# A change to a kernel

A Trainium2 kernel in raw Bass. Each change is traced through the code before it is run; then its result is given, and at the end why.

## The inputs

From the reference program:

~~~python
kernel_name = 'mk_early_fusion_embed_d1_tok_img768_r4_630dcc'
~~~

The reference program's inputs, by name, type and shape:

~~~text
x: float32 [16, 3, 128, 128]
x_txt: int32 [16, 128]
L0_tok_ln_weight: float32 [3840]
L0_tok_ln_bias: float32 [3840]
L0_tok_proj_weight: float32 [192, 3840]
L0_tok_proj_bias: float32 [192]
L0_txt_wte: float32 [50257, 192]
L0_txt_W_proj: float32 [512, 192]
L0_txt_ln_w: float32 [192]
L0_txt_ln_b: float32 [192]
L0_txt_W_val: float32 [512, 192]
L0_txt_W_out: float32 [192, 512]
L0_txt_trace0: float32 [8, 64, 64]
L0_attn_qkv_w: float32 [576, 192]
L0_attn_proj_w: float32 [192, 192]
L0_attn_proj_b: float32 [192]
L0_attn_rand_matrix: float32 [12, 16, 32]
L0_ffn_weight_t: int8 [192, 192]
L0_ffn_bias: float32 [192]
~~~

## The kernel

This version passes the check below. Parts that the changes do not touch are left out, as marked.

~~~python
from contextlib import ExitStack
import concourse.bass as bass
from concourse import mybir
ALU = mybir.AluOpType
ACT = mybir.ActivationFunctionType
AX = mybir.AxisListType
F32 = mybir.dt.float32
BF16 = mybir.dt.bfloat16
I32 = mybir.dt.int32
I8 = mybir.dt.int8
B, CH, IMG = 16, 3, 128
PATCH = 16
NW = IMG // PATCH
WIN = PATCH + 2
ROWS = CH * WIN
PIX = ROWS * WIN
PCH = -(-PIX // 128)
PK = PATCH * PATCH * 5 * CH
SEQ = 128
SPB = 8
TT = SEQ // SPB
D = 192
DA, DB = 128, D - 128
NHT, DT = 8, 64
HT = NHT * DT
NH, DH, M = 12, 16, 32
G = 3
HG = NH // G
GD, GM = HG * DH, HG * M
GO = GD + HG
NP = NW * NW
KB = PK // 8
ZB = PATCH // 2 * CH * WIN
TOK = NP + SEQ
PAIRS = B // 2
PT = 2 * TOK
EPS = 1e-5
ATT_EPS = 1e-12
ACT_SCALE = 0.02
EFF_SCALE = 0.02 * 0.01
LR, DECAY = 0.1, 0.99
MAGIC = 1.5 * 2.0 ** 23
def early_fusion_embed(nc, x, x_txt, ln_weight, ln_bias, proj_weight, proj_bias, wte, W_proj, ln_w, ln_b,
                       W_val, W_out, trace0, qkv_w, att_proj_w, att_proj_b, rand_matrix, ffn_w, ffn_b, out):
    with ExitStack() as ctx:
        def sb(name, shape, dt=F32):
            return ctx.enter_context(nc.sbuf_tensor(name, shape, dt))
        def sem(name):
            return ctx.enter_context(nc.semaphore(name))
        bank = [ctx.enter_context(nc.psum_tensor(f"bank{i}", [128, 512], F32)) for i in range(8)]
        ident = sb("ident", [128, 128])
        identb = sb("identb", [128, 128], BF16)
# ... lines 53 to 76 left out
        H = rows[:, 0:PAIRS * 3 * D].rearrange("p (t d) -> p t d", d=D)
# ... lines 78 to 94 left out
        mult = sb("mult", [128, PIX])
# ... lines 96 to 106 left out
        def cut(parts, cols):
            lo = at[0]
            at[0] += cols
            return arena[0:parts, lo:at[0]]
# ... lines 111 to 117 left out
        U = cut(128, 4 * D).rearrange("p (j d) -> p j d", j=4)
        assert 2 * PCH * 128 >= PK // 2
        HP = arena[:, 14400 - NW * D:14400].rearrange("p (w d) -> p w d", w=NW)
# ... lines 121 to 135 left out
        hb = cut(128, 3 * D).rearrange("p (t d) -> p t d", t=3)
        st1, mv1 = cut(128, 18).rearrange("p (t s) -> p t s", t=3), cut(128, 6).rearrange("p (t s) -> p t s", t=3)
        st2, mv2 = cut(128, 18).rearrange("p (t s) -> p t s", t=3), cut(128, 6).rearrange("p (t s) -> p t s", t=3)
        ve1, rs1, ve2, rs2 = cut(128, 3), cut(128, 3), cut(128, 3), cut(128, 3)
        assert at[0] <= 14400 - NW * D
        q8 = sb("q8", [128, 3 * D], BF16)
        qT_a, qT_b = sb("qT_a", [DA, PT], BF16), sb("qT_b", [DB, PT], BF16)
        loads = ["idx", "idx2", "pwb", "norm", "nrow", "wqk", "wv", "wo", "wp", "lnt", "wval", "wout",
                 "tr0", "rand", "ffnw", "fbias", "pb", "aob"]
# ... lines 145 to 167 left out
        xc_padded = sem("xc_padded")
        regrouped = [sem(f"regrouped{p}") for p in range(PAIRS)]
        tx_mm, tx_evac = sem("tx_mm"), sem("tx_evac")
        const_ready = sem("const_ready")
        ln1_stats, ln1_mv, ln1_ve, ln1_rstd, xn_ready = (
            sem("ln1_stats"), sem("ln1_mv"), sem("ln1_ve"), sem("ln1_rstd"), sem("xn_ready"))
        ln2_stats, ln2_mv, ln2_ve, ln2_rstd = sem("ln2_stats"), sem("ln2_mv"), sem("ln2_ve"), sem("ln2_rstd")
        xn2_ready, xr_ready, q8_ready, hb_ready = sem("xn2_ready"), sem("xr_ready"), sem("q8_ready"), sem("hb_ready")
        xT_mm, b6_evac, b7_evac = sem("xT_mm"), sem("b6_evac"), sem("b7_evac")
        qk_mm, k_copied, k_squared, q_split = sem("qk_mm"), sem("k_copied"), sem("k_squared"), sem("q_split")
        lg_mm, exp_done = sem("lg_mm"), sem("exp_done")
        v_mm, kv_mm, kvm_ready = sem("v_mm"), sem("kv_mm"), sem("kvm_ready")
        out_mm, rden_ready, o_ready, oT_mm = sem("out_mm"), sem("rden_ready"), sem("o_ready"), sem("oT_mm")
        proj_mm, rows_freed, ct_mm, ffn_mm, stored = (
            sem("proj_mm"), sem("rows_freed"), sem("ct_mm"), sem("ffn_mm"), sem("stored"))
        xp4 = xp[:].rearrange("p (r c) s -> p c r s", c=CH)
        mult4 = mult[:].rearrange("p (r c s) -> p c r s", c=CH, r=WIN)
        mult3 = mult[:].rearrange("p (r s) -> p r s", s=WIN)
        junk3 = junk[:].rearrange("p (r s) -> p r s", s=WIN)
        RINGS = [(0.0, 0, 0), (1.0, 1, 0), (1.0, 0, 1), (3.0, 1, 1), (4.0, 2, 1), (4.0, 1, 2), (5.0, 2, 2)]
        SHIFT = [(0, 0), (0, -1), (0, 1), (-1, 0), (1, 0)]
        def window(t4, dy, dx, rows=PATCH):
            return t4[:, :, 1 + dy:1 + dy + rows, 1 + dx:1 + dx + PATCH]
        def rows_of(col, t):
            lo = (SEQ, 0, 2 * SEQ)[t]
            return col[:, lo:lo + 128]
        def batches():
            yield "wqk", [(wqk[:, g, 0:DA], g * 128) for g in range(G)], wqkT_a[:, :]
            yield "wqk", [(wqk[:, g, DA:D], g * 128) for g in range(G)], wqkT_b[:, :]
            for lo, hi, dst in ((0, DA, wvoT_a), (DA, D, wvoT_b)):
                yield "wvo", [(wv_a[:, lo:hi], 0), (wv_b[:, lo:hi], DA), (wo_a[:, lo:hi], D),
# ... lines 199 to 208 left out
        EARLY = list(batches())
        NE = len(EARLY)
        LATE = [([(wf_a[:, (4 * k + j) * 128:(4 * k + j + 1) * 128], j * DA) for j in range(4)],
# ... lines 212 to 214 left out
        LATE_BANK = (1, 4, 2, 3)
        TEXT_AT = {3: (0, 1), 7: tuple(range(2, PAIRS - 1))}
        def steps(eng, step):
            step(0, (True, False, False))
            step(1, (True, True, False))
            with eng.Fori(2, PAIRS, 1) as s:
                step(s, (True, True, True))
            step(PAIRS, (False, True, True))
            step(PAIRS + 1, (False, False, True))
        def wait_apart(eng, semaphore, count):
            eng.wait_ge(semaphore, count)
            eng.sem_inc(passed, 1)
        def freed(s, on, what):
            if not on[2]:
                return s + 1
            before = 3 * s - 4 if on[1] else 3 * s - 5
            order = ["proj", "v", "ffn"] if on[0] else ["proj", "ffn"]
            return before + order.index(what) + 1
        def freed6(s, on, what):
            if not on[2]:
                return s + 1
            return (2 * s - 2 if on[1] else 2 * s - 3) + ("proj", "v").index(what) + 1
        def rows_bank(n):
            return 2 + 2 * (n % 3) if n < 6 else 6
        def norm_rows(eng, q):
            eng.wait_ge(norm3_ready, q + 1)
            eng.dma_start(nrow[q:6:3, :], norm3[:, q, :, :].rearrange("p v k -> p (v k)")).then_inc(ld["nrow"], 16)
        block = ctx.enter_context(nc.Block())
        @block.sync
        def _(sp):
            def load(dst, src, name):
                sp.dma_start(dst, src).then_inc(ld[name], 16)
            def row(t):
                return t.rearrange("(a k) -> a k", a=1)
            def load_pw(k):
                sl = slice(k * PK // 4, (k + 1) * PK // 4)
                sp.dma_start(pw_a[:, sl], proj_weight[0:DA, sl]).then_inc(ldpwa[k], 16)
            load(idx[:, 0:TT], x_txt.rearrange("b (s t) -> (b s) t", t=TT), "idx")
            load(norm[:, 0, :], ln_weight.rearrange("(p k) -> p k", p=128), "norm")
            sp.wait_ge(idx_zeroed, 1)
            load(idx[0:127, TT:TT + 2], x_txt.rearrange("b (s t) -> (b s) t", t=TT)[1:128, 0:2], "idx2")
            load_pw(0)
            norm_rows(sp, 0)
            norm_rows(sp, 2)
            load_pw(1)
            load(wv_a[:, :], qkv_w[2 * D:2 * D + DA, :], "wv")
# ... lines 261 to 270 left out
            load(wout_b[:, :], W_out[DA:D, :], "wout")
            sp.wait_ge(tr0_zeroed, 1)
            for e in range(2):
                load(tr0[e * DT:(e + 1) * DT, :, e * DT:(e + 1) * DT],
                     trace0.rearrange("(j e) p q -> e p j q", e=2)[e], "tr0")
            for k in range(2):
                load(pw_b[64 * k:64 * k + 64, :], proj_weight[DA:D, k * PK // 2:(k + 1) * PK // 2], "pwb")
            sp.wait_ge(xp_zeroed, 4)
            for h in range(NW):
                y0, y1 = max(PATCH * h - 1, 0), min(PATCH * (h + 1) + 1, IMG)
                r0 = y0 - (PATCH * h - 1)
                for c in range(CH):
                    sp.dma_start(xp4[h * B:(h + 1) * B, c, r0:r0 + y1 - y0, 1:1 + IMG],
                                 x[:, c, y0:y1, :]).then_inc(ldx[h], 16)
            load(pb_a[:, :], proj_bias[0:DA].rearrange("(k a) -> k a", a=1), "pb")
            load(pb_b[:, :], proj_bias[DA:D].rearrange("(k a) -> k a", a=1), "pb")
            for k in range(2):
                load(rnd[k * GD:(k + 1) * GD, :, :], rand_matrix.rearrange("(g h) d m -> (h d) g m", h=HG), "rand")
            load(ffn8_a[:, :], ffn_w[0:DA, :], "ffnw")
            load(ffn8_b[:, :], ffn_w[DA:D, :], "ffnw")
            load(fbias[:, :], row(ffn_b).broadcast_to([128, D]), "fbias")
            load(wvoT_b[DB:DB + 1, D:2 * D], row(att_proj_b), "aob")
            for b in range(B):
                if b == 0:
                    sp.wait_ge(hp_ready, NW)
                lo = (b % 2) * NP
                sp.dma_start(H[lo:lo + NP, 3 * (b // 2), :],
                             HP[b::B, :, :]).then_inc(regrouped[b // 2], 16)
            def step(s, on):
                if on[2]:
                    p = s - 2
                    sp.wait_ge(rows_freed, freed(s, on, "ffn"))
                    sp.dma_start(out[bass.ds(2 * p, 2), 0:NP, :],
                                 H[:, bass.ds(3 * p, 1), :].rearrange("p t d -> p (t d)")).then_inc(stored, 16)
                    sp.dma_start(out[bass.ds(2 * p, 2), NP:TOK, :].rearrange("b n d -> n b d"),
                                 H[:, bass.ds(3 * p + 1, 2), :]).then_inc(stored, 16)
            steps(sp, step)
            sp.wait_ge(stored, 32 * PAIRS)
        @block.scalar
        def _(act):
            act.dma_start(norm[:, 1, :], ln_bias.rearrange("(p k) -> p k", p=128)).then_inc(ld["norm"], 16)
            for k in range(2):
                act.dma_start(wqk[k * GD:(k + 1) * GD, :, :],
                              qkv_w[k * D:(k + 1) * D, :].rearrange("(g p) d -> p g d", p=GD)).then_inc(ld["wqk"], 16)
            norm_rows(act, 1)
            for n, (what, src, dst) in enumerate(EARLY):
                act.wait_ge(wt_mm, n + 1)
                parts, cols = dst.shape
                if what == "tr0":
                    nc.scalar.mul(dst, bank[n % 2][0:parts, 0:cols], DECAY).then_inc(wt_evac, 1)
                else:
                    nc.scalar.copy(dst, bank[n % 2][0:parts, 0:cols]).then_inc(wt_evac, 1)
            act.wait_ge(xhT_zeroed, 2)
            for g in range(TT // 4):
                for k, (dst, parts) in enumerate(((xhT_a, DA), (xhT_b, DB + 1))):
                    act.wait_ge(tt_mm, 2 * g + k + 1)
                    for t in range(4):
                        o = dst[:, :, 1:SEQ + 1].rearrange("p b (s t) -> p b s t", t=TT)[:, :, :, 4 * g + t]
                        i = bank[4 + k][0:parts, t * 128:(t + 1) * 128].rearrange("p (b s) -> p b s", b=B)
                        ins = nc.scalar.copy(o, i)
                    ins.then_inc(tt_evac, 1)
            def chain_copy(n, pairs):
                act.wait_ge(chain_mm, n)
                for dst, src in pairs:
                    ins = nc.scalar.copy(dst, src)
                ins.then_inc(chain_ready, 1)
            act.wait_ge(c_mm, 1)
            nc.scalar.copy(cs_a[:, :], bank[2][:, 0:D])
            nc.scalar.copy(cs_b[:, :], bank[3][0:DB + 1, 0:D]).then_inc(cs_ready, 1)
            chain_copy(1, [(m1_a, bank[2][:, :]), (m1_b, bank[3][0:DB, :])])
            def patch_squares(w):
                act.wait_ge(xc_ready, w + 1)
                if w >= 1:
                    act.wait_ge(pv_ready, w)
                nc.scalar.activation(xsq, xc[:, w % 2, 0:PIX], ACT.Square).then_inc(xsq_ready, 1)
            def patch_evac(w):
                for k in range(2):
                    act.wait_ge(px_mm, 2 * w + k + 1)
                    if w >= 2 and k == 0:
                        act.wait_ge(pm_mm, w - 1)
                    nc.scalar.copy(xcT[:, w % 2, 4 * k:4 * k + 4, :].rearrange("p c n -> p (c n)"),
                                   bank[6 + k][:, :]).then_inc(px_evac, 1)
            patch_evac(0)
            for n, (src, dst) in enumerate(LATE[0:3]):
                act.wait_ge(wt_mm, NE + n + 1)
                nc.scalar.copy(dst, bank[LATE_BANK[n]][:, :].rearrange("p (j d) -> p j d", d=dst.shape[2])).then_inc(wt_evac, 1)
            def text_out(p):
                act.wait_ge(tx_mm, p + 1)
                nc.scalar.copy(H[:, 3 * p + 1:3 * p + 3, :].rearrange("p t d -> p (t d)"),
                               bank[p % 2][:, 0:2 * D]).then_inc(tx_evac, 1)
# ... lines 361 to 371 left out
            def step(s, on):
                def key_features(*tiles):
                    for t in tiles:
                        act.wait_ge(lg_mm, 6 * s - 6 + t + 1)
                        nc.scalar.activation(kf[:, t, :], bank[2 + t % 2][:, 0:G * GM], ACT.Exp).then_inc(exp_done, 1)
                def query_features(*groups):
                    for g in groups:
                        act.wait_ge(lg_mm, 6 * s - 6 + 3 + g + 1)
                        nc.scalar.activation(qf[:, g, :], bank[2 + (3 + g) % 2][:, 0:PT],
                                             ACT.Exp).then_inc(exp_done, 1)
                if on[1]:
                    key_features(0, 1)
                if on[2]:
                    act.wait_ge(oT_mm, 2 * s - 3)
                    nc.scalar.copy(oT_a, bank[6][:, 0:PT]).then_inc(b6_evac, 1)
                    act.wait_ge(oT_mm, 2 * s - 2)
                    nc.scalar.copy(oT_b[0:DB, :], bank[7][0:DB, 0:PT]).then_inc(b7_evac, 1)
                if on[1]:
                    key_features(2)
                    query_features(0)
                if on[0]:
                    act.wait_ge(xT_mm, 2 * s + 1)
                    nc.scalar.copy(xT_a, bank[6][:, 0:PT]).then_inc(b6_evac, 1)
                    act.wait_ge(xT_mm, 2 * s + 2)
                    nc.scalar.copy(xT_b, bank[7][0:DB, 0:PT]).then_inc(b7_evac, 1)
                if on == (True, False, False):
                    text_out(PAIRS - 1)
                if on[1]:
                    query_features(1, 2)
                if on[0]:
                    for g in range(G + 1):
                        if g < G:
                            act.wait_ge(qk_mm, 3 * s + g + 1)
                            z = bank[4 + g % 2]
                            nc.scalar.activation(Sq[GD:128, g, :], z[0:GD, 0:PT], ACT.Square)
                            nc.scalar.copy(Sq[0:GD, g, :], z[0:GD, 0:PT]).then_inc(q_split, 1)
                        if g > 0:
                            act.wait_ge(k_copied, 3 * s + g)
                            nc.scalar.activation(Sk[0:GD, g - 1, :], Sk[GD:128, g - 1, :],
                                                 ACT.Square).then_inc(k_squared, 1)
                    act.wait_ge(v_mm, s + 1)
                    for i in range(2):
                        nc.scalar.copy(vp[i * NP:(i + 1) * NP, :, i, 0:GD],
                                       bank[0][i * NP:(i + 1) * NP, 0:D].rearrange("p (g n) -> p g n", g=G))
                    nc.scalar.copy(vt[:, 0, :, 0:GD], bank[0][:, D:2 * D].rearrange("p (g n) -> p g n", g=G))
                    nc.scalar.copy(vt[:, 1, :, 0:GD],
                                   bank[1][:, 0:D].rearrange("p (g n) -> p g n", g=G)).then_inc(rows_freed, 1)
                if on[2]:
                    act.wait_ge(ct_mm, s - 2 + 1)
                    b7 = bank[7][:, :].bitcast(BF16)
                    nc.scalar.copy(qT_a[:, :], b7[:, 0:PT])
                    nc.scalar.copy(qT_b[:, :], b7[0:DB, PT:2 * PT]).then_inc(b7_evac, 1)
            steps(act, step)
        @block.gpsimd
        def _(pool):
            chain = [0]
            def link(ins):
                chain[0] += 1
                ins.then_inc(pool_done, 1)
                pool.wait_ge(pool_done, chain[0])
            nc.gpsimd.memset(idx[:, TT:TT + 2], 0).then_inc(idx_zeroed, 1)
            link(nc.gpsimd.memset(ident[:, :], 0.0))
            nc.gpsimd.affine_select(out=ident[:, :], in_=ident[:, :], compare_op=ALU.not_equal, fill=1.0, base=0,
                                    pattern=[[-1, 128]], channel_multiplier=1).then_inc(ident_ready, 1)
            link(nc.gpsimd.memset(sel[:, :, :], 1.0))
            flat = sel[:, :, :].rearrange("p a n -> p (a n)")
            nc.gpsimd.affine_select(out=flat[:, 0:192], in_=flat[:, 0:192], compare_op=ALU.is_ge, fill=0.0, base=2,
# ... lines 439 to 441 left out
            for t in range(TT + 2):
# ... lines 443 to 446 left out
                pool.indirect_dma_start(tok[:, t, :], None, wte,
                                        bass.IndirectOffsetOnAxis(idx[:, t:t + 1], 0)).then_inc(ldtok[t], 16)
            nc.gpsimd.memset(half[:, :], -0.5).then_inc(half_ready, 1)
            link(nc.gpsimd.memset(edge[:, :], 1.0))
# ... lines 451 to 454 left out
            for g in range(TT // 4):
                pool.wait_ge(ts_ready, 4 * g + 4)
                sl = slice(4 * g, 4 * g + 4)
                link(nc.gpsimd.tensor_scalar(tve[:, sl], tmv[:, sl, 1], EPS, None, ALU.add))
                nc.gpsimd.tensor_tensor(trs[:, sl], tve[:, sl], half[:, 0:4], ALU.pow).then_inc(tr_ready, 1)
                for n in (2 * g, 2 * g + 1):
# ... lines 461 to 481 left out
            def step(s, on):
                if on[0]:
                    wait_apart(pool, ln1_mv, s + 1)
                    nc.gpsimd.tensor_scalar(ve1, mv1[:, :, 1], EPS, None, ALU.add).then_inc(ln1_ve, 1)
                    pool.wait_ge(ln1_ve, s + 1)
                    nc.gpsimd.tensor_tensor(rs1, ve1, half[:, 0:3], ALU.pow).then_inc(ln1_rstd, 1)
                if on[2]:
                    wait_apart(pool, ln2_mv, s - 1)
                    nc.gpsimd.tensor_scalar(ve2, mv2[:, :, 1], EPS, None, ALU.add).then_inc(ln2_ve, 1)
                    pool.wait_ge(ln2_ve, s - 1)
                    nc.gpsimd.tensor_tensor(rs2, ve2, half[:, 0:3], ALU.pow).then_inc(ln2_rstd, 1)
                    nc.gpsimd.tensor_tensor(hb, H[:, bass.ds(3 * (s - 2), 3), :], fb3, ALU.add).then_inc(hb_ready, 1)
            steps(pool, step)
        @block.vector
        def _(dve):
            chain = [0]
            def link(ins):
                chain[0] += 1
                ins.then_inc(dve_done, 1)
                dve.wait_ge(dve_done, chain[0])
# ... lines 502 to 519 left out
            def weigh(n):
                pw, c, cst = (pw_a, n, cst_a) if n < 8 else (pw_b, n - 8, cst_b)
                if n >= 8:
                    dve.wait_ge(ld["pwb"], 32)
                elif n % 2 == 0:
                    dve.wait_ge(ldpwa[n // 2], 16)
                lo = rows_bank(n)
                p = pw[:, c * KB:(c + 1) * KB]
                dve.wait_ge(bc_mm, n + 1)
                link(nc.vector.tensor_tensor_reduce(junk[:, 0:KB], p, bank[lo + 1][:, 0:KB], 1.0, 0.0,
                                                    ALU.mult, ALU.add, cst[:, 2 + c:3 + c]))
                nc.vector.tensor_tensor(p, p, bank[lo][:, 0:KB], ALU.mult).then_inc(bc_read, 1)
            for n in range(6):
                weigh(n)
            def text_weights():
                dve.wait_ge(ld["wp"], 16)
                dve.wait_ge(ld["lnt"], 32)
                for j in range(4):
                    nc.vector.tensor_tensor_reduce(U[:, j, :], wp[:, j, 0:D], lnbt[:, :], 1.0, 0.0,
                                                   ALU.mult, ALU.add, wp[:, j, D:D + 1])
                    ins = nc.vector.tensor_tensor(wp[:, j, 0:D], wp[:, j, 0:D], lnwt[:, :], ALU.mult)
                ins.then_inc(wp_ready, 1)
            dve.wait_ge(xh_set, 1)
            def text_stats(g):
                for t in range(4 * g, 4 * g + 4):
                    dve.wait_ge(ldtok[t], 16)
                    ins = nc.vector.bn_stats(tst[:, t, :], tok[:, t, :])
                link(ins)
                for t in range(4 * g, 4 * g + 4):
                    nc.vector.bn_aggr(tmv[:, t, :], tst[:, t, :]).then_inc(ts_ready, 1)
            def text_norm(g):
                dve.wait_ge(tr_ready, g + 1)
                dve.wait_ge(ts_ready, 4 * g + 4)
                for t in range(4 * g, 4 * g + 4):
                    ins = nc.vector.tensor_scalar(xh[:, t, 0:D], tok[:, t, :], tmv[:, t, 0:1], trs[:, t:t + 1],
                                                  ALU.subtract, ALU.mult)
                if g == TT // 4 - 1:
                    dve.wait_ge(edge_ready, 1)
                    link(nc.vector.tensor_reduce(inner[:, :], edge[:, :], AX.X, ALU.min))
                    ins = nc.vector.tensor_scalar(xhm[:, :, :], xh[:, TT - 2:TT, :], inner[:, 0:1], None, ALU.mult)
                ins.then_inc(xh_ready, 1)
            def fold(pw, wf4, rows, copies):
                src = pw.rearrange("p (i j s c) -> p s c i j", i=rows, j=PATCH, s=5)
                for n in copies:
                    v = window(wf4, *SHIFT[n], rows)
                    ins = nc.vector.tensor_tensor(v, v, src[:, n], ALU.add)
                    if n < 4:
                        link(ins)
                return ins
            def patch_centre(w):
# ... lines 570 to 580 left out
                nc.vector.tensor_scalar(xc[:, w % 2, 0:PIX].rearrange("p (r s) -> p r s", s=WIN), win,
                                        nmu[:, w:w + 1], None, ALU.add).then_inc(xc_ready, 1)
            wfa4 = wf_a[:, 0:PIX].rearrange("p (r c s) -> p c r s", c=CH, s=WIN)
            wfb4 = wf_b[:, ZB:ZB + PIX].rearrange("p (r c s) -> p c r s", c=CH, s=WIN)
# ... lines 585 to 616 left out
            nc.vector.tensor_scalar(dg_b[DB:128, :], ident[DB:128, DB:128], cst_b[DB:128, 0:1], None,
                                    ALU.mult).then_inc(dg_ready, 1)
            def attention_constants():
                dve.wait_ge(ld["rand"], 32)
# ... lines 621 to 632 left out
                nc.vector.tensor_copy(ffnw_b[:, :], ffn8_b[:, :].bitcast(I8)).then_inc(ffnw_ready, 1)
                nc.vector.tensor_copy(identb[:, :], ident[:, :]).then_inc(ident_ready, 1)
                link(nc.vector.memset(headmask[:, :], 0.0))
                for h in range(HG):
                    ins = nc.vector.memset(headmask[h * M:(h + 1) * M, h * DH:(h + 1) * DH], 1.0)
                link(ins)
            def patch_var(w):
                dve.wait_ge(xsq_ready, w + 1)
                nc.vector.tensor_tensor_reduce(junk[:, :], xsq, mult[:, :], 1.0 / PK, 0.0, ALU.mult, ALU.add,
                                               pvar[:, w:w + 1]).then_inc(pv_ready, 1)
            def patch_out(w):
                dve.wait_ge(pr_ready, w + 1)
                dve.wait_ge(pm_mm, w + 1)
                nc.vector.scalar_tensor_tensor(out=HP[:, w, :], in0=bank[4 + w % 2][:, 0:D], scalar=prs[:, w:w + 1],
                                               in1=cbc[:, :], op0=ALU.mult, op1=ALU.add).then_inc(hp_ready, 1)
            def trace_step():
                dve.wait_ge(tr_zeroed, 1)
                dve.wait_ge(chain_mm, 2)
                dve.wait_ge(wt_evac, NE)
                for e in range(2):
                    lo, hi = e * DT, (e + 1) * DT
                    ins = nc.vector.scalar_tensor_tensor(
                        out=trT[lo:hi, :, lo:hi],
                        in0=bank[0][lo:hi, :].rearrange("p (j q) -> p j q", j=4)[:, :, lo:hi],
                        scalar=LR / (B * (SEQ - 2)), in1=tr0T[lo:hi, :, lo:hi], op0=ALU.mult, op1=ALU.add)
                ins.then_inc(chain_ready, 1)
            dve.wait_ge(wt_mm, NE + 4)
            dve.wait_ge(wt_evac, NE + 3)
            nc.vector.tensor_tensor(wfT[:, :, DA:D], wfT[:, :, DA:D],
                                    bank[LATE_BANK[3]][:, :].rearrange("p (j d) -> p j d", d=DB),
                                    ALU.add).then_inc(wfT_ready, 1)
            dve.wait_ge(cbc_mm, 1)
            nc.vector.tensor_copy(cbc[:, :], bank[5][:, 0:D]).then_inc(cbc_ready, 1)
# ... lines 666 to 681 left out
            def step(s, on):
                if on[0]:
                    if not on[2]:
                        dve.wait_ge(regrouped[s], 32)
                    wait_apart(dve, tx_evac, s + 1)
                    Hs = H[:, bass.ds(3 * s, 3), :]
                    for t in range(3):
                        nc.vector.bn_stats(st1[:, t, :], Hs[:, t, :]).then_inc(ln1_stats, 1)
                    wait_apart(dve, ln1_stats, 3 * s + 3)
                    for t in range(3):
                        ins = nc.vector.bn_aggr(mv1[:, t, :], st1[:, t, :])
                    ins.then_inc(ln1_mv, 1)
                if on[0]:
                    dve.wait_ge(ln1_rstd, s + 1)
                    for t in range(3):
                        ins = nc.vector.tensor_scalar(xn[:, t, :], Hs[:, t, :], mv1[:, t, 0:1], rs1[:, t:t + 1],
                                                      ALU.subtract, ALU.mult)
                    ins.then_inc(xn_ready, 1)
                if on[2]:
                    p = s - 2
                    dve.wait_ge(proj_mm, s - 1)
                    Hp = H[:, bass.ds(3 * p, 3), :]
                    nc.vector.tensor_tensor(Hp[:, 0:2, :], bank[0][:, 0:2 * D].rearrange("p (t d) -> p t d", t=2),
                                            Hp[:, 0:2, :], ALU.add)
                    nc.vector.tensor_tensor(Hp[:, 2, :], bank[1][:, 0:D], Hp[:, 2, :], ALU.add).then_inc(rows_freed, 1)
                    wait_apart(dve, rows_freed, freed(s, on, "proj"))
                    for t in range(3):
                        nc.vector.bn_stats(st2[:, t, :], Hp[:, t, :]).then_inc(ln2_stats, 1)
                    wait_apart(dve, ln2_stats, 3 * s - 3)
                    for t in range(3):
                        ins = nc.vector.bn_aggr(mv2[:, t, :], st2[:, t, :])
                    ins.then_inc(ln2_mv, 1)
                if on[0]:
                    for g in range(G):
                        dve.wait_ge(qk_mm, 3 * s + g + 1)
                        z = bank[4 + g % 2]
                        nc.vector.tensor_copy(Sk[GD:128, g, :], z[GD:128, 0:PT]).then_inc(k_copied, 1)
                def quantise():
                    dve.wait_ge(ln2_rstd, s - 1)
                    for t in range(3):
                        ins = nc.vector.tensor_scalar(xn2[:, t * D:(t + 1) * D], Hp[:, t, :], mv2[:, t, 0:1],
                                                      rs2[:, t:t + 1], ALU.subtract, ALU.mult)
                    ins.then_inc(xn2_ready, 1)
                    dve.wait_ge(xn2_ready, s - 1)
                    nc.vector.tensor_scalar(xn2, xn2, 1.0 / ACT_SCALE, MAGIC, ALU.mult, ALU.add).then_inc(xr_ready, 1)
                    dve.wait_ge(xr_ready, 2 * s - 3)
                    nc.vector.tensor_scalar(xn2, xn2, MAGIC + 127.0, MAGIC - 128.0, ALU.min, ALU.max).then_inc(xr_ready, 1)
                    dve.wait_ge(xr_ready, 2 * s - 2)
                    nc.vector.tensor_scalar(q8[:, :], xn2, MAGIC, None, ALU.subtract).then_inc(q8_ready, 1)
                def mask_products():
                    dve.wait_ge(kv_mm, s)
                    kv = bank[6][:, 0:2 * G * (GD + 1)].rearrange("p (a n) -> p a n", a=2 * G)
                    km = kvm.rearrange("p g i n -> p (g i) n")
                    nc.vector.tensor_tensor(km[:, :, 0:GD], kv[:, :, 0:GD],
                                            headmask[:, :].unsqueeze(1).broadcast_to([128, 2 * G, GD]), ALU.mult)
                    nc.vector.tensor_tensor(km[:, :, GD:GO], kv[:, :, GD:GD + 1].broadcast_to([128, 2 * G, HG]),
                                            headmask[:, ::DH].unsqueeze(1).broadcast_to([128, 2 * G, HG]),
                                            ALU.mult).then_inc(kvm_ready, 1)
                if on[2] and on[0]:
                    quantise()
                if on[1]:
                    mask_products()
                if on[2] and not on[0]:
                    quantise()
                if on[1]:
                    def over_sum(dst, parts, sums, rows):
                        return nc.vector.scalar_tensor_tensor(
                            out=dst.rearrange("p (g h d) -> p g h d", g=G, h=HG),
                            in0=sums.unsqueeze(3).broadcast_to([parts, G, HG, DH]), scalar=1.0 / (ATT_EPS * M),
                            in1=rows[:, :, 0:GD].rearrange("p g (h d) -> p g h d", h=HG), op0=ALU.min, op1=ALU.mult)
                    texts = bank[5][:, 0:2 * G * GO].rearrange("p (t g n) -> p t g n", t=2, g=G)
                    patches = bank[4][:, 0:2 * G * GO].rearrange("p (g i n) -> p g i n", g=G, i=2)
                    dve.wait_ge(out_mm, 2 * s - 1)
                    nc.vector.reciprocal(rden[:, 1:3], texts[:, :, :, GD:GO]).then_inc(rden_ready, 1)
                    dve.wait_ge(out_mm, 2 * s)
                    for i in range(2):
                        own = slice(i * NP, (i + 1) * NP)
                        ins = nc.vector.reciprocal(rden[own, 0], patches[own, :, i, GD:GO])
                    ins.then_inc(rden_ready, 1)
                    dve.wait_ge(rden_ready, 2 * s - 1)
                    for t in (1, 2):
                        over_sum(orow[:, t, :], 128, rden[:, t], texts[:, t - 1])
                    dve.wait_ge(rden_ready, 2 * s)
                    for i in range(2):
                        own = slice(i * NP, (i + 1) * NP)
                        ins = over_sum(orow[own, 0, :], NP, rden[own, 0], patches[own, :, i])
                    ins.then_inc(o_ready, 1)
                if on[2]:
                    dve.wait_ge(ffn_mm, s - 1)
                    dve.wait_ge(hb_ready, s - 1)
                    nc.vector.scalar_tensor_tensor(out=Hp[:, 0:2, :], in0=bank[0][:, 0:2 * D].rearrange("p (t d) -> p t d", t=2),
                                                   scalar=EFF_SCALE, in1=hb[:, 0:2, :], op0=ALU.mult, op1=ALU.add)
                    nc.vector.scalar_tensor_tensor(out=Hp[:, 2, :], in0=bank[1][:, 0:D], scalar=EFF_SCALE,
                                                   in1=hb[:, 2, :], op0=ALU.mult, op1=ALU.add).then_inc(rows_freed, 1)
                if on == (True, True, False):
                    for p in range(2, PAIRS):
                        dve.wait_ge(regrouped[p], 32)
            steps(dve, step)
        @block.tensor
        def _(pe):
            def turn(dst, src, lo=0, idt=ident):
                n = src.shape[0]
                return nc.tensor.transpose(dst, src, idt[lo:lo + n, lo:lo + n])
            def spread(n):
                if n >= 3:
                    pe.wait_ge(bc_read, n - 2 if n < 6 else n)
                c, which = n % 4, (0, 2, 1)[n // 4]
                for k in range(2):
                    ins = nc.tensor.matmul(bank[rows_bank(n) + k][:, 0:KB], sel[:, which, :],
                                           nrow4[:, k, 16 * c:16 * c + 16, :], start=True, stop=True)
                ins.then_inc(bc_mm, 1)
            need = {"wqk": [("wqk", 32)], "wvo": [("wv", 32), ("wo", 32)], "wval": [("wval", 16)],
                    "wout": [("wout", 32)], "tr0": [("tr0", 32)]}
            def early(n):
                what, src, dst = EARLY[n]
                for name, count in need.get(what, []):
                    pe.wait_ge(ld[name], count)
                if what == "wp":
                    pe.wait_ge(wp_ready, 1)
                if n >= 2:
                    pe.wait_ge(wt_evac, n - 1)
                for a, c in src:
                    ins = turn(bank[n % 2][0:a.shape[1], c:c + a.shape[0]], a)
                ins.then_inc(wt_mm, 1)
            pe.wait_ge(ident_ready, 1)
# ... lines 807 to 835 left out
            def text_rows(p):
                if p == 0:
                    pe.wait_ge(chain_ready, 4)
                if p >= 2:
                    pe.wait_ge(tx_evac, p - 1)
                for b in (2 * p, 2 * p + 1):
                    ins = accumulate(bank[p % 2][:, (b % 2) * D:(b % 2 + 1) * D],
                                     [(xhT_a[:, b, 0:SEQ], gs_a[:, :]), (xhT_b[:, b, 0:SEQ], gs_b[:, :])])
                ins.then_inc(tx_mm, 1)
            def patch_turn(w):
                pe.wait_ge(xc_ready, w + 1)
                for k in range(2):
                    if w >= 1:
                        pe.wait_ge(px_evac, 2 * w + k - 1)
                    for c in range(4):
                        j = 4 * k + c
                        ins = turn(bank[6 + k][:, c * 128:(c + 1) * 128], xc[:, w % 2, j * 128:(j + 1) * 128])
                    ins.then_inc(px_mm, 1)
            def patch_mul(w):
                pe.wait_ge(px_evac, 2 * w + 2)
                if w == 0:
                    pe.wait_ge(wfT_ready, 1)
                if w == 1:
                    pe.wait_ge(cbc_ready, 1)
                if w >= 2:
                    pe.wait_ge(hp_ready, w - 1)
                for j in range(PCH):
                    ins = nc.tensor.matmul(bank[4 + w % 2][:, 0:D], xcT[:, w % 2, j, :], wfT[:, j, :],
                                           start=(j == 0), stop=(j == PCH - 1))
                ins.then_inc(pm_mm, 1)
            def accumulate(dst, pairs):
                for n, (a, b) in enumerate(pairs):
                    ins = nc.tensor.matmul(dst, a, b, start=(n == 0), stop=(n == len(pairs) - 1))
                return ins
            def chain_a():
                pe.wait_ge(cs_ready, 1)
                accumulate(bank[2][:, :], [(cs_a[:, 0:DA], wpT_a[:, :]), (cs_b[:, 0:DA], wpT_b[:, :])])
                accumulate(bank[3][0:DB, :], [(cs_a[:, DA:D], wpT_a[:, :]),
                                              (cs_b[:, DA:D], wpT_b[:, :])]).then_inc(chain_mm, 1)
            def chain_b():
                pe.wait_ge(chain_ready, 1)
                pe.wait_ge(wt_evac, NE)
                for j in range(4):
                    sl = slice(j * 128, (j + 1) * 128)
                    ins = accumulate(bank[0][:, sl], [(wvalT_a[:, sl], m1_a[:, sl]), (wvalT_b[:, sl], m1_b[:, sl])])
                ins.then_inc(chain_mm, 1)
            def chain_c():
                pe.wait_ge(chain_ready, 2)
                pe.wait_ge(wfT_ready, 1)
                for j in range(4):
                    ins = accumulate(bank[2 + j // 2][:, (j % 2) * D:(j % 2 + 1) * D], [(trT[:, j, :], woutT[:, j, :])])
                ins.then_inc(chain_mm, 1)
            def chain_d():
                pe.wait_ge(chain_ready, 3)
                pe.wait_ge(wt_evac, NE + 2)
                accumulate(bank[0][:, 0:D], [(wp[:, j, 0:DA], U[:, j, :]) for j in range(4)])
                accumulate(bank[1][0:DB + 1, 0:D],
                           [(wp[:, j, DA:D + 1], U[:, j, :]) for j in range(4)]).then_inc(chain_mm, 1)
# ... lines 894 to 932 left out
            def turn_rows(what, dst_sem):
                for k, (lo, hi) in enumerate(((0, DA), (DA, D))):
                    for t in range(3):
                        ins = turn(rows_of(bank[6 + k][0:hi - lo, :], t), what[:, t, lo:hi])
                    ins.then_inc(dst_sem, 1)
            def step(s, on):
                first = on == (True, False, False)
                second = on == (True, True, False)
                def key_logits(*tiles):
                    for t in tiles:
                        if not (second and t < 2):
                            pe.wait_ge(exp_done, 6 * s - 6 + t - 1)
                        for g in range(G):
                            ins = accumulate(bank[2 + t % 2][:, g * GM:(g + 1) * GM],
                                             [(rows_of(Sk[:, g, :], t), bdk[:, g, :])])
                        ins.then_inc(lg_mm, 1)
                def query_logits(*groups):
                    for g in groups:
                        pe.wait_ge(exp_done, 6 * s - 6 + 3 + g - 1)
                        accumulate(bank[2 + (3 + g) % 2][:, 0:PT], [(bdq[:, g, :], Sq[:, g, :])]).then_inc(lg_mm, 1)
                if on[1]:
                    pe.wait_ge(k_squared, 3 * s)
                    pe.wait_ge(q_split, 3 * s)
                    key_logits(0, 1)
                if on[2]:
                    pe.wait_ge(o_ready, s - 1)
                    pe.wait_ge(kvm_ready, s - 1)
                    pe.wait_ge(b7_evac, freed(s, on, "proj") - 1)
                    turn_rows(orow, oT_mm)
                if on[1]:
                    key_logits(2)
                    query_logits(0)
                if on[2]:
                    pe.wait_ge(b6_evac, freed6(s, on, "proj"))
                    pe.wait_ge(b7_evac, freed(s, on, "proj"))
                    pe.wait_ge(rows_freed, freed(s, on, "proj") - 1)
                    for t in range(3):
                        ins = accumulate(bank[t // 2][:, (t % 2) * D:(t % 2 + 1) * D],
                                         [(rows_of(oT_a, t), wvoT_a[:, D:2 * D]), (rows_of(oT_b, t), wvoT_b[:, D:2 * D])])
                    ins.then_inc(proj_mm, 1)
                if on[0]:
                    pe.wait_ge(xn_ready, s + 1)
                    if not first:
                        pe.wait_ge(b6_evac, freed6(s, on, "v") - 1)
                        pe.wait_ge(b7_evac, freed(s, on, "v") - 1)
                    turn_rows(xn, xT_mm)
                    if first:
                        text_rows(PAIRS - 1)
                if on[1]:
                    query_logits(1, 2)
                if on[0]:
                    pe.wait_ge(b6_evac, freed6(s, on, "v"))
                    pe.wait_ge(b7_evac, freed(s, on, "v"))
                    for g in range(G):
                        if g == 2:
                            pe.wait_ge(k_copied, 3 * s + 1)
                            pe.wait_ge(q_split, 3 * s + 1)
                        sl = slice(g * 128, (g + 1) * 128)
                        accumulate(bank[4 + g % 2][:, 0:PT],
                                   [(wqkT_a[:, sl], xT_a), (wqkT_b[:, sl], xT_b)]).then_inc(qk_mm, 1)
                if on[1]:
                    if second:
                        pe.wait_ge(rows_freed, 1)
                    pe.wait_ge(exp_done, 6 * s - 6 + 3)
                    for g in range(G):
# ... lines 998 to 1001 left out
                            ins = nc.tensor.matmul(bank[6][:, c + i * (GD + 1):c + (i + 1) * (GD + 1)],
                                                   kf[:, 1 + i, f], vt[:, i, g, :], start=False, stop=(i == 1))
                    ins.then_inc(kv_mm, 1)
                if on[0]:
                    if first:
                        pe.wait_ge(tx_evac, PAIRS)
                    else:
                        pe.wait_ge(rows_freed, freed(s, on, "v") - 1)
                    for t in range(3):
                        ins = accumulate(bank[t // 2][:, (t % 2) * D:(t % 2 + 1) * D],
                                         [(rows_of(xT_a, t), wvoT_a[:, 0:D]), (rows_of(xT_b, t), wvoT_b[0:DB, 0:D])])
                    ins.then_inc(v_mm, 1)
                def quantised_rows():
                    pe.wait_ge(q8_ready, s - 1)
                    pe.wait_ge(b7_evac, freed(s, on, "ffn") - 1)
                    b7 = bank[7][:, :].bitcast(BF16)
                    for t in range(3):
                        turn(b7[:, t * 128:(t + 1) * 128], q8[:, t * D:t * D + DA], idt=identb)
                        ins = turn(b7[0:DB, PT + t * 128:PT + (t + 1) * 128], q8[:, t * D + DA:(t + 1) * D], idt=identb)
                    ins.then_inc(ct_mm, 1)
                def attend():
                    pe.wait_ge(kvm_ready, s)
                    pe.wait_ge(exp_done, 6 * s)
                    if on[0]:
                        pe.wait_ge(k_copied, 3 * s + 2)
                        pe.wait_ge(q_split, 3 * s + 2)
                    for t in (1, 2):
                        for g in range(G):
                            ins = accumulate(bank[5][:, ((t - 1) * G + g) * GO:((t - 1) * G + g + 1) * GO],
                                             [(rows_of(qf[:, g, :], t), kvm[:, g, t - 1, :])])
                    ins.then_inc(out_mm, 1)
                    if on[0]:
                        pe.wait_ge(k_copied, 3 * s + 3)
                        pe.wait_ge(q_split, 3 * s + 3)
                    for g in range(G):
                        ins = accumulate(bank[4][:, 2 * g * GO:2 * (g + 1) * GO],
                                         [(rows_of(qf[:, g, :], 0), kvm[:, g].rearrange("p i n -> p (i n)"))])
                    ins.then_inc(out_mm, 1)
                if on[2] and on[0]:
                    quantised_rows()
                if on[1]:
                    attend()
                if on[2] and not on[0]:
                    quantised_rows()
                if on[2]:
                    pe.wait_ge(b7_evac, freed(s, on, "ffn"))
                    pe.wait_ge(rows_freed, freed(s, on, "ffn") - 1)
                    for t in range(3):
                        sl = slice(t * 128, (t + 1) * 128)
                        ins = accumulate(bank[t // 2][:, (t % 2) * D:(t % 2 + 1) * D],
                                         [(qT_a[:, sl], ffnw_a[:, :]), (qT_b[:, sl], ffnw_b[:, :])])
                    ins.then_inc(ffn_mm, 1)
            steps(pe, step)
_INS = ["x", "x_txt", "L0_tok_ln_weight", "L0_tok_ln_bias", "L0_tok_proj_weight", "L0_tok_proj_bias", "L0_txt_wte",
        "L0_txt_W_proj", "L0_txt_ln_w", "L0_txt_ln_b", "L0_txt_W_val", "L0_txt_W_out", "L0_txt_trace0",
        "L0_attn_qkv_w", "L0_attn_proj_w", "L0_attn_proj_b", "L0_attn_rand_matrix", "L0_ffn_weight_t", "L0_ffn_bias"]
_OUT = ((B, TOK, D), "float32")
def kernel(**inputs):
    import numpy as _np
    import concourse.bacc as _bacc
    from concourse import mybir as _mybir
    from concourse.bass_utils import run_bass_kernel_spmd as _run
    nc = _bacc.Bacc("TRN2", target_bir_lowering=False, num_devices=1)
    arrays, args = {}, []
    for name in _INS:
        a = _np.ascontiguousarray(inputs[name])
        if a.dtype == _np.int8:
            a = a.view(_np.int32)
        arrays[f"in_{name}_dram"] = a
        args.append(nc.dram_tensor(f"in_{name}_dram", a.shape, _mybir.dt.from_np(a.dtype), kind="ExternalInput").ap())
    dt = _mybir.dt.from_np(_np.dtype(_OUT[1]))
    args.append(nc.dram_tensor("out_dram", _OUT[0], dt, kind="ExternalOutput").ap())
    early_fusion_embed(nc, *args)
    r = _run(nc, [arrays], core_ids=[0])
    return r.results[0]["out_dram"]
~~~

## The check

Each version is built for the chip and then run in the instruction-level simulator with its race detector on. The run must end, and the outputs must be finite and agree with the reference within bounds. A version can fail by a data race, a semaphore race, a deadlock, NaN or inf, wrong values, a read of memory that it has not written, or a refusal by the build. The simulator fills memory that was never written with NaN and refuses most reads of bytes that still belong to an earlier tile. The race detector takes semaphore waits and drains, with what follows from them, as order. Queue order serves between TensorE's matmuls and transposes, except in the row-tile case below; on another engine it does not order a compute instruction's write after an earlier compute instruction's read, whatever the distance. It also counts as data races, when nothing orders them, two engines on one PSUM bank and 32-partition quadrant, reads included; two matmuls from different row tiles of one tiling mode into one bank and quadrant; and two Pool instructions in which different Q7 cores both read or both write the same 16 partitions, the cores being counted from each operand's start partition. A wait on an engine's compute instruction covers its earlier compute instructions. Most reads of SBUF or PSUM bytes last written under another tensor's name are refused, padding included.

## Change 1, to the kernel above

~~~diff
--- before.py
+++ after.py
@@ -180,6 +180,7 @@
         out_mm, rden_ready, o_ready, oT_mm = sem("out_mm"), sem("rden_ready"), sem("o_ready"), sem("oT_mm")
         proj_mm, rows_freed, ct_mm, ffn_mm, stored = (
             sem("proj_mm"), sem("rows_freed"), sem("ct_mm"), sem("ffn_mm"), sem("stored"))
+        tile_summed, tile_final = sem("tile_summed"), sem("tile_final")
         xp4 = xp[:].rearrange("p (r c) s -> p c r s", c=CH)
         mult4 = mult[:].rearrange("p (r c s) -> p c r s", c=CH, r=WIN)
         mult3 = mult[:].rearrange("p (r s) -> p r s", s=WIN)
@@ -299,9 +300,14 @@
             def step(s, on):
                 if on[2]:
                     p = s - 2
-                    sp.wait_ge(rows_freed, freed(s, on, "ffn"))
+                    if on[1]:
+                        sp.wait_ge(rows_freed, freed(s, on, "ffn"))
+                    else:
+                        sp.wait_ge(tile_final, 1)
                     sp.dma_start(out[bass.ds(2 * p, 2), 0:NP, :],
                                  H[:, bass.ds(3 * p, 1), :].rearrange("p t d -> p (t d)")).then_inc(stored, 16)
+                    if not on[1]:
+                        sp.wait_ge(tile_final, 3)
                     sp.dma_start(out[bass.ds(2 * p, 2), NP:TOK, :].rearrange("b n d -> n b d"),
                                  H[:, bass.ds(3 * p + 1, 2), :]).then_inc(stored, 16)
             steps(sp, step)
@@ -419,8 +425,11 @@
                 if on[2]:
                     act.wait_ge(ct_mm, s - 2 + 1)
                     b7 = bank[7][:, :].bitcast(BF16)
-                    nc.scalar.copy(qT_a[:, :], b7[:, 0:PT])
-                    nc.scalar.copy(qT_b[:, :], b7[0:DB, PT:2 * PT]).then_inc(b7_evac, 1)
+                    if on[1]:
+                        nc.scalar.copy(qT_a[:, :], b7[:, 0:PT])
+                        nc.scalar.copy(qT_b[:, :], b7[0:DB, PT:2 * PT]).then_inc(b7_evac, 1)
+                    else:
+                        nc.scalar.copy(qT_a[:, :], b7[:, 0:PT]).then_inc(b7_evac, 1)
             steps(act, step)
         @block.gpsimd
         def _(pool):
@@ -699,14 +708,27 @@
                     ins.then_inc(xn_ready, 1)
                 if on[2]:
                     p = s - 2
+                    Hp = H[:, bass.ds(3 * p, 3), :]
+                    rows01 = bank[0][:, 0:2 * D].rearrange("p (t d) -> p t d", t=2)
+                if on[2] and not on[1]:
+                    for t in range(3):
+                        dve.wait_ge(proj_mm, s - 1 + t)
+                        ins = nc.vector.tensor_tensor(Hp[:, t, :], bank[t // 2][:, (t % 2) * D:(t % 2 + 1) * D],
+                                                      Hp[:, t, :], ALU.add)
+                        ins.then_inc(tile_summed, 1)
+                        if t > 0:
+                            dve.wait_ge(tile_summed, t)
+                            nc.vector.bn_stats(st2[:, t - 1, :], Hp[:, t - 1, :]).then_inc(ln2_stats, 1)
+                    dve.wait_ge(tile_summed, 3)
+                    nc.vector.bn_stats(st2[:, 2, :], Hp[:, 2, :]).then_inc(ln2_stats, 1)
+                elif on[2]:
                     dve.wait_ge(proj_mm, s - 1)
-                    Hp = H[:, bass.ds(3 * p, 3), :]
-                    nc.vector.tensor_tensor(Hp[:, 0:2, :], bank[0][:, 0:2 * D].rearrange("p (t d) -> p t d", t=2),
-                                            Hp[:, 0:2, :], ALU.add)
+                    nc.vector.tensor_tensor(Hp[:, 0:2, :], rows01, Hp[:, 0:2, :], ALU.add)
                     nc.vector.tensor_tensor(Hp[:, 2, :], bank[1][:, 0:D], Hp[:, 2, :], ALU.add).then_inc(rows_freed, 1)
                     wait_apart(dve, rows_freed, freed(s, on, "proj"))
                     for t in range(3):
                         nc.vector.bn_stats(st2[:, t, :], Hp[:, t, :]).then_inc(ln2_stats, 1)
+                if on[2]:
                     wait_apart(dve, ln2_stats, 3 * s - 3)
                     for t in range(3):
                         ins = nc.vector.bn_aggr(mv2[:, t, :], st2[:, t, :])
@@ -766,10 +788,19 @@
                         own = slice(i * NP, (i + 1) * NP)
                         ins = over_sum(orow[own, 0, :], NP, rden[own, 0], patches[own, :, i])
                     ins.then_inc(o_ready, 1)
-                if on[2]:
+                if on[2] and not on[1]:
+                    dve.wait_ge(ct_mm, s - 1)
+                    nc.vector.tensor_copy(qT_b[:, :], bank[7][0:DB, :].bitcast(BF16)[:, PT:2 * PT]).then_inc(b7_evac, 1)
+                    dve.wait_ge(hb_ready, s - 1)
+                    for t in range(3):
+                        dve.wait_ge(ffn_mm, s - 1 + t)
+                        nc.vector.scalar_tensor_tensor(
+                            out=Hp[:, t, :], in0=bank[t // 2][:, (t % 2) * D:(t % 2 + 1) * D], scalar=EFF_SCALE,
+                            in1=hb[:, t, :], op0=ALU.mult, op1=ALU.add).then_inc(tile_final, 1)
+                elif on[2]:
                     dve.wait_ge(ffn_mm, s - 1)
                     dve.wait_ge(hb_ready, s - 1)
-                    nc.vector.scalar_tensor_tensor(out=Hp[:, 0:2, :], in0=bank[0][:, 0:2 * D].rearrange("p (t d) -> p t d", t=2),
+                    nc.vector.scalar_tensor_tensor(out=Hp[:, 0:2, :], in0=rows01,
                                                    scalar=EFF_SCALE, in1=hb[:, 0:2, :], op0=ALU.mult, op1=ALU.add)
                     nc.vector.scalar_tensor_tensor(out=Hp[:, 2, :], in0=bank[1][:, 0:D], scalar=EFF_SCALE,
                                                    in1=hb[:, 2, :], op0=ALU.mult, op1=ALU.add).then_inc(rows_freed, 1)
@@ -969,7 +1000,8 @@
                     for t in range(3):
                         ins = accumulate(bank[t // 2][:, (t % 2) * D:(t % 2 + 1) * D],
                                          [(rows_of(oT_a, t), wvoT_a[:, D:2 * D]), (rows_of(oT_b, t), wvoT_b[:, D:2 * D])])
-                    ins.then_inc(proj_mm, 1)
+                        if t == 2 or not on[1]:
+                            ins.then_inc(proj_mm, 1)
                 if on[0]:
                     pe.wait_ge(xn_ready, s + 1)
                     if not first:
@@ -1044,13 +1076,17 @@
                 if on[2] and not on[0]:
                     quantised_rows()
                 if on[2]:
-                    pe.wait_ge(b7_evac, freed(s, on, "ffn"))
-                    pe.wait_ge(rows_freed, freed(s, on, "ffn") - 1)
+                    pe.wait_ge(b7_evac, freed(s, on, "ffn") + (not on[1]))
+                    if on[1]:
+                        pe.wait_ge(rows_freed, freed(s, on, "ffn") - 1)
+                    else:
+                        pe.wait_ge(tile_summed, 3)
                     for t in range(3):
                         sl = slice(t * 128, (t + 1) * 128)
                         ins = accumulate(bank[t // 2][:, (t % 2) * D:(t % 2 + 1) * D],
                                          [(qT_a[:, sl], ffnw_a[:, :]), (qT_b[:, sl], ffnw_b[:, :])])
-                    ins.then_inc(ffn_mm, 1)
+                        if t == 2 or not on[1]:
+                            ins.then_inc(ffn_mm, 1)
             steps(pe, step)
 _INS = ["x", "x_txt", "L0_tok_ln_weight", "L0_tok_ln_bias", "L0_tok_proj_weight", "L0_tok_proj_bias", "L0_txt_wte",
         "L0_txt_W_proj", "L0_txt_ln_w", "L0_txt_ln_b", "L0_txt_W_val", "L0_txt_W_out", "L0_txt_trace0",
~~~

### Trace

1. The hunks in the diff's order.
 - Names: new semaphores `tile_summed` and `tile_final`.
 - SP `step`: the last step (`on[1]` false) waits on `tile_final` at 1, then 3, in place of `rows_freed`.
 - ACT `step`: in the last step only `qT_a` is copied out of bank 7, with one `b7_evac`.
 - DVE projection hunk: in the last step the sum of banks 0 and 1 into `Hp` goes one tile at a time, waits on `proj_mm`, and increments `tile_summed`. `bn_stats` into `st2` is interleaved.
 - DVE final hunk: in the last step DVE copies `qT_b` out of bank 7, then combines each tile with `hb` and increments `tile_final`.
 - PE projection: in the last step `proj_mm` goes up once per tile.
 - PE ffn: `b7_evac` is awaited one higher, `tile_summed` at 3 replaces `rows_freed`, and `ffn_mm` goes up once per tile.

2. Which steps take the new branches? `steps` with `PAIRS` = 8 runs s = 0, 1, a loop over 2..7, then 8 with `(False, True, True)` and 9 with `(False, False, True)`. `on[2] and not on[1]` holds only at s = 9, where s is a plain integer. First trips and a middle trip (s = 5) keep the old instruction order. The one difference there is `freed(s, on, "ffn") + (not on[1])`, which adds `False`, numerically 0, to a loop expression. The printed lines do not show how the builder takes a bool; as an integer it changes nothing.

3. Counts at s = 9. `rows_freed` holds 1 after s = 0, 2 after s = 1, 2 + 18 = 20 after s = 7, and 22 after s = 8. `freed(9, on, "proj")` is 3·9 − 5 + 0 + 1 = 23, so PE's wait at 23 − 1 = 22 is met. Nothing printed waits on a higher `rows_freed`: SP's and PE's ffn waits moved to `tile_final` and `tile_summed`. `wait_apart(dve, rows_freed, ...)` is gone in this step, along with its `passed` increment; no printed line waits on `passed`.

4. `b7_evac` also holds 22 before s = 9. ACT's `oT_b` copy makes 23. `quantised_rows` waits for 24 − 1 = 23. Afterwards ACT's `qT_a` and DVE's `qT_b` make 24 and 25, and PE waits for 24 + 1 = 25. Both must land, in either order, so the wait cannot pass on one alone. No deadlock appears here: DVE reaches its copy after `quantise()`, which supplies `q8_ready`, which PE needs for `ct_mm` (7 from s = 2..8, then 8 = s − 1).

5. `ln2_stats`: seven earlier steps give 21, the last adds 3, and `wait_apart` asks for 3·9 − 3 = 24. Tile sums: `dve.wait_ge(tile_summed, t)` precedes `bn_stats` of tile t − 1, and 3 precedes that of tile 2, so each `Hp` tile is complete before it is read. This chain holds.

6. Now the projection hand-off. Before s = 9, `proj_mm` is 7. PE runs:
 `for t in range(3): ins = accumulate(bank[t // 2][:, (t % 2) * D:(t % 2 + 1) * D], ...)` with `ins.then_inc(proj_mm, 1)` for each t.
 Tile 0 goes to bank 0 columns 0..191 and takes the count to 8. Tile 1 goes to bank 0 columns 192..383 and gives 9. Tile 2 goes to bank 1 columns 0..191 and gives 10.
 DVE runs `dve.wait_ge(proj_mm, s - 1 + t)`, that is 8, 9, 10.

7. Question: is DVE's read of tile 0 kept apart from PE's write of tile 1? When the count is 8, DVE starts `tensor_tensor(Hp[:, 0, :], bank[0][:, 0:192], ...)` over all 128 partitions. PE has no wait between its t = 0 and t = 1 matmuls; its two `accumulate` matmuls for t = 1 follow directly and write all four quadrants of bank 0. DVE waits for 9 only before its own t = 1 instruction, after issuing the t = 0 read. Nothing makes the read finish before the write, or the write finish before the read. The columns are disjoint, but the Trainium skill's PSUM page states that the collision is per bank and 32-partition quadrant, whatever the address, and that the hardware does not arbitrate. The suspicion therefore stands: PE writes bank 0 while DVE reads bank 0, with no order. In the replaced code one `proj_mm` came after all three tiles, so PE was finished with both banks.

8. Is there a cover further on? PE's next waits in s = 9 are `q8_ready` and those after it, all behind t = 2 of the projection. They cannot order t = 1. Tile 2 in bank 1 is clear of DVE's bank 0 reads.

9. The bank 7 copies. After `ct_mm` reaches 8, ACT waits `act.wait_ge(ct_mm, s - 2 + 1)` and reads `b7[:, 0:PT]` on partitions 0..127. DVE waits `dve.wait_ge(ct_mm, s - 1)` and reads bank 7 on partitions 0..63. The waits are for the same value, and neither engine waits on the other. Two engines read one bank in quadrants 0 and 1; read against read is included in the check and in the PSUM page's measurements. This is a second unordered conflict. The operand itself is legal: VectorE reads PSUM in bf16 and writes `qT_b` in SBUF.

10. The ffn hand-off repeats step 7. `ffn_mm` is 7 before the step, and PE makes 8, 9, 10 with no wait between tiles. DVE at 8 reads bank 0 columns 0..191 while PE writes bank 0 columns 192..383 for t = 1. The wait `pe.wait_ge(tile_summed, 3)` orders only the earlier sums before the ffn matmuls.

11. SP: `tile_final` 1 means `Hp` tile 0 is written, and `H[:, 3p]` is what the first store reads; 3 covers tiles 1 and 2. The final `stored` count of 32·8 is unchanged. These lines are sound. `hb_ready` at 8 still precedes the use of `hb`.

12. Weighing. The counts close and no deadlock or semaphore race shows. Values would be right if accesses were serialised. Three bank conflicts at s = 9 have no ordering line: bank 0 in the projection, bank 7 in the two copies, and bank 0 in the ffn. The projection conflict is met first, and it follows from the missing order rather than from one lucky schedule. The bool addend of step 2 is a slight alternative as a build refusal. The forecast is a data race by PSUM bank conflict, between PE's tile 1 matmul and DVE's tile 0 `tensor_tensor`.

Verdict before the run: it fails with a data race (chance of passing: 3 in 100).

### Result

The version failed with a data race.

~~~text
PsumBankConflict: PSUM bank conflict (core 0): DVE READ(bank0) and the earlier PE WRITE(bank0) both use PSUM bank 0, partitions 0-31, and nothing orders them: the earlier instruction is PE instruction #902 and engine DVE is only synchronized with PE instructions through #900.
Prior Instruction I-2144 :  PE Matmult out=[dt.float32@bank0_set+192:[[512, 128], [1, 192]]] in=[dt.float32@wvoT_b_set+192:[[384, 65], [1, 192]], dt.float32@arena_set+8136:[[14400, 65], [1, 128]]] start_tensor_calc=False stop_tensor_calc=True tile_size=(128, 128) tile_position=(0, 0)  update:S[proj_mm]++1
Current Instruction I-1302 : DVE TensorTensor wait:S[proj_mm]>=8 out=[dt.float32@rows_set+4032:[[6544, 128], [1, 192]]] in=[dt.float32@bank0_set:[[512, 128], [1, 192]], dt.float32@rows_set+4032:[[6544, 128], [1, 192]]] op=AluOpType.add  update:S[tile_summed]++1
~~~

## Trying a fix

Step 7 found it: PE #902 (I-2144) writes tile 1 at `bank0_set+192` while DVE I-1302, released by `proj_mm`>=8 and synchronized only through PE #900, reads bank 0. Step 10 repeats it in the ffn; step 9's unordered bank 7 reads need separate banks too.

~~~diff
--- before.py
+++ after.py
@@ -714,5 +714,5 @@
                     for t in range(3):
                         dve.wait_ge(proj_mm, s - 1 + t)
-                        ins = nc.vector.tensor_tensor(Hp[:, t, :], bank[t // 2][:, (t % 2) * D:(t % 2 + 1) * D],
+                        ins = nc.vector.tensor_tensor(Hp[:, t, :], bank[t][:, 0:D],
                                                       Hp[:, t, :], ALU.add)
                         ins.then_inc(tile_summed, 1)
@@ -791,10 +791,10 @@
                 if on[2] and not on[1]:
                     dve.wait_ge(ct_mm, s - 1)
-                    nc.vector.tensor_copy(qT_b[:, :], bank[7][0:DB, :].bitcast(BF16)[:, PT:2 * PT]).then_inc(b7_evac, 1)
+                    nc.vector.tensor_copy(qT_b[:, :], bank[6][0:DB, :].bitcast(BF16)[:, PT:2 * PT]).then_inc(b7_evac, 1)
                     dve.wait_ge(hb_ready, s - 1)
                     for t in range(3):
                         dve.wait_ge(ffn_mm, s - 1 + t)
                         nc.vector.scalar_tensor_tensor(
-                            out=Hp[:, t, :], in0=bank[t // 2][:, (t % 2) * D:(t % 2 + 1) * D], scalar=EFF_SCALE,
+                            out=Hp[:, t, :], in0=bank[t][:, 0:D], scalar=EFF_SCALE,
                             in1=hb[:, t, :], op0=ALU.mult, op1=ALU.add).then_inc(tile_final, 1)
                 elif on[2]:
@@ -999,5 +999,6 @@
                     pe.wait_ge(rows_freed, freed(s, on, "proj") - 1)
                     for t in range(3):
-                        ins = accumulate(bank[t // 2][:, (t % 2) * D:(t % 2 + 1) * D],
+                        dst = bank[t // 2][:, (t % 2) * D:(t % 2 + 1) * D] if on[1] else bank[t][:, 0:D]
+                        ins = accumulate(dst,
                                          [(rows_of(oT_a, t), wvoT_a[:, D:2 * D]), (rows_of(oT_b, t), wvoT_b[:, D:2 * D])])
                         if t == 2 or not on[1]:
@@ -1050,5 +1051,6 @@
                     for t in range(3):
                         turn(b7[:, t * 128:(t + 1) * 128], q8[:, t * D:t * D + DA], idt=identb)
-                        ins = turn(b7[0:DB, PT + t * 128:PT + (t + 1) * 128], q8[:, t * D + DA:(t + 1) * D], idt=identb)
+                        low = bank[7 if on[1] else 6][0:DB, :].bitcast(BF16)
+                        ins = turn(low[:, PT + t * 128:PT + (t + 1) * 128], q8[:, t * D + DA:(t + 1) * D], idt=identb)
                     ins.then_inc(ct_mm, 1)
                 def attend():
@@ -1084,5 +1086,6 @@
                     for t in range(3):
                         sl = slice(t * 128, (t + 1) * 128)
-                        ins = accumulate(bank[t // 2][:, (t % 2) * D:(t % 2 + 1) * D],
+                        dst = bank[t // 2][:, (t % 2) * D:(t % 2 + 1) * D] if on[1] else bank[t][:, 0:D]
+                        ins = accumulate(dst,
                                          [(qT_a[:, sl], ffnw_a[:, :]), (qT_b[:, sl], ffnw_b[:, :])])
                         if t == 2 or not on[1]:
~~~

Tiles 0, 1 and 2 get banks 0, 1 and 2 at s = 9. Bank 2's last readers are covered by PE's `exp_done` wait at 48 in `attend`. The `qT_b` transposes move to bank 6, which `b6_evac` at 16 and `kvm_ready` at 8 free. No count changes. `tile_summed` at 3 still guards reuse by the ffn. The remaining risk is an unseen conflict behind the first message, which looks small. Chance of passing: 90 in 100.

The patched version passed the check.

The run confirms that the patched version passes the whole check; it was not run on a chip. The patch cures the fault: at s = 9 tiles 0, 1 and 2 use banks 0, 1 and 2, and `qT_b` is copied from bank 6. It adds no wait, changes no count, and keeps every hand-off per tile. The ffn and `qT_b` hunks were not tested alone, so no run proves that each was needed. The bank 7 reads did not strictly need separate banks: a wait that orders one copy after the other would also remove that conflict.

## Why change 1 failed

The deciding rule, in the check and the skill's PSUM page, is that accesses by two engines to one bank and 32-partition quadrant, with nothing that orders them, conflict even at different columns, reads included. Before the change, one `proj_mm` and one `ffn_mm` came after all three tiles, and ACT alone copied out of bank 7.

A chip could be harmed too, if the two accesses overlap in time: the PSUM page measures `PSUM_COLLISION` with wrong read data for a TensorE write beside a VectorE read; this kernel on a chip is not run.

The trace in hindsight. The forecast was right. Steps 6 and 7 decided it. The recounts agree: `rows_freed` 22, `b7_evac` 22 and then 25, `ln2_stats` 24.

Step 2's doubt about adding a bool is settled, since the program was built and run. Steps 9 and 10 named two further conflicts, in bank 7 and in bank 0 for the ffn. The message does not reach them, so no run shows them. The patched version has neither: the `qT_b` transposes move to bank 6, which PE's earlier wait `pe.wait_ge(b6_evac, freed6(s, on, "proj"))`, for 16, has freed, and each ffn tile has its own bank.

To carry over. When a semaphore that was raised once after several matmul tiles is raised per tile, check that the tile being read and the tiles still to be written lie in different PSUM banks (or quadrants), or that a wait orders the read and the writes; disjoint columns alone do not help.
